# A change to a kernel

A Trainium2 kernel in raw Bass. Each change is traced through the code before it is run; then its result is given, and at the end why.

## The inputs

From the reference program:

~~~python
kernel_name = 'mk_decoder_postln_d1_seqx_r8_23e088'
~~~

The reference program's inputs, by name, type and shape:

~~~text
x: float32 [4, 256, 256]
itok_BxS_13_99985: int32 [4, 256]
ctx_2048: float32 [4, 256, 256]
L0_attn_Wq: float32 [256, 256]
L0_attn_bq: float32 [256]
L0_attn_Wk: float32 [256, 256]
L0_attn_bk: float32 [256]
L0_attn_Wv: float32 [256, 256]
L0_attn_bv: float32 [256]
L0_attn_Wo: float32 [256, 256]
L0_attn_bo: float32 [256]
L0_ffn_w_fc: float32 [1024, 256]
L0_ffn_w_proj: float32 [256, 1024]
~~~

## The kernel

This version passes the check below. Parts that the changes do not touch are left out, as marked.

~~~python
from contextlib import ExitStack
import numpy as np
import concourse.bass as bass
from concourse import mybir
F32 = mybir.dt.float32
I32 = mybir.dt.int32
U8 = mybir.dt.uint8
BF16 = mybir.dt.bfloat16
ALU = mybir.AluOpType
ACT = mybir.ActivationFunctionType
AX = mybir.AxisListType
P = 128
B, T, F = 4, 256, 256
HEADS, DH = 4, 64
E = 4
HID = 1024
ST = T // P
KT = F // P
OT = HID // P
VOCAB = 12500
PER_EXPERT = VOCAB // E
EPS = 1e-5
QBLK = 64
QMAX = 15
SHRINKS = [float(np.float32(s)) for s in np.linspace(0.4, 1.0, 16)]
NS = len(SHRINKS)
WCOLS = 2 * HID * F // P
FC_COLS = WCOLS // 2
CH = 640
CH_END = (1024, 512)
CH_MAX = max(CH, *CH_END)
NCH = B + 2
STARTS = [c * CH for c in range(B)] + [B * CH, B * CH + CH_END[0]]
WBLK = WCOLS // P
LAG = 2
RING = 3
ROUND = 1.5 * 2.0 ** 23
CANDS_A1, CANDS_M2, CANDS_M1, CANDS_E2 = 10, 11, 13, 10
FAR = 1000.0
EARLY_OT = (STARTS[-1] - FC_COLS) // F
assert STARTS[-1] + CH_END[1] == WCOLS and STARTS[-1] == FC_COLS + EARLY_OT * F and B * CH >= FC_COLS
def build_decoder(nc, x, tok, ctx_w, Wq, bq, Wk, bk, Wv, bv, Wo, bo, w_fc, w_proj, out):
    with ExitStack() as ctx:
        def sb(name, shape, dt=F32):
            return ctx.enter_context(nc.sbuf_tensor(name, shape, dt))
        def bank(name):
            return ctx.enter_context(nc.psum_tensor(name, [P, 512], F32))
        def sem(name):
            return ctx.enter_context(nc.semaphore(name))
# ... lines 50 to 57 left out
        ident = sb("ident", [P, P])
        shrink = sb("shrink", [P, NS])
        mhalf = sb("mhalf", [P, ST])
        eps_s = sb("eps_s", [P, ST])
        w_nat = sb("w_nat", [P, WCOLS])
        wT = sb("wT", [P, WBLK, P])
        wide = sb("wide", [P, B, OT * T])
        prob = wide[:, 0, :].rearrange("p (h s t) -> p h s t", h=HEADS, s=ST)
        probT = wide[:, 1, :].rearrange("p (h s t) -> p h s t", h=HEADS, s=ST)
# ... lines 67 to 93 left out
        rstd = sb("rstd", [P, 4, ST])
        base = sb("base", [P, CH_MAX // QBLK])
        amax = sb("amax", [P, CH_MAX // QBLK])
        rbase = sb("rbase", [P, CH_MAX // QBLK])
        a_n = sb("a_n", [P, CH_MAX])
        z_s = sb("z_s", [P, RING, CH_MAX], U8)
        g_s = sb("g_s", [P, RING, CH_MAX])
        e_s = sb("e_s", [P, RING, CH_MAX])
        errs = sb("errs", [P, NS, CH_MAX // QBLK])
        emin = sb("emin", [P, CH_MAX // QBLK])
        cand = sb("cand", [P, NS, CH_MAX // QBLK])
        best = sb("best", [P, CH_MAX // QBLK])
        scale = sb("scale", [P, CH_MAX // QBLK])
        rscale = sb("rscale", [P, CH_MAX // QBLK])
        t_w = sb("t_w", [P, CH_MAX])
        wq_nat = sb("wq_nat", [P, CH_MAX])
        relu_s = sb("relu_s", [P, 2, 2, T])
        r3 = sb("r3", [P, 2, ST, F])
        y_out = sb("y_out", [P, 2, ST, F])
        tr_ps, pt_ps, s0_ps, s1_ps = (bank(n) for n in ("tr_ps", "pt_ps", "s0_ps", "s1_ps"))
        a_ps, b_ps, h_ps, y_ps = (bank(n) for n in ("a_ps", "b_ps", "h_ps", "y_ps"))
        s_ps = (s0_ps, s1_ps)
        cx_ps = (h_ps, y_ps)
        f1_ps = (s0_ps, s1_ps, a_ps, b_ps)
        f2_ps = (h_ps, y_ps, tr_ps, pt_ps)
        def two(ps):
            return ps[:, :].rearrange("p (a t) -> p a t", a=2)
        per = dict(
            x_loaded=16, xT_ready=1, xT_sb=1, xb_ready=1,
            q_ready=1, q_sb=KT, k_ready=1, k_sb=KT, v_ready=1, v_sb=1,
            s_ready=HEADS, nmax_ready=HEADS, p_sb=HEADS * ST, pt_ready=HEADS, pt_sb=HEADS,
            f_ready=1, rinv_ready=1, f_sb=1, fT_ready=1, fT_sb=KT, o_ready=1, r1_ready=1,
            bst1=ST, mv1=ST, ve1=1, rstd1=1, x1_ready=ST, x1T_ready=1, x1T_sb=E,
            h_ready=1, tanh_ready=1, u_ready=1, p_ready=1, pm_ready=E, y_ready=1, r2_ready=1,
            bst2=ST, mv2=ST, ve2=1, rstd2=1, x2_ready=ST, x2T_ready=1, x2T_sb=1, x2_kept=16,
            f1_ready=OT // 2, relu_ready=OT // 2, h2_ready=OT // 2, f2_ready=1, r3_ready=1,
            bst3=ST, mv3=ST, ve3=1, rstd3=1, y_sb=ST, even_y_kept=16, odd_y_kept=16,
            amax_ready=1, base_ready=1, rbase_ready=1, ratio_ready=1, a_ready=1,
            z_ready=NS, g_ready=NS, e_ready=NS, err_ready=NS,
            emin_ready=1, ne_ready=1, cand_ready=1, best_ready=1, scale_ready=1, rscale_ready=1,
            tw_ready=1, tc_ready=1, qw_ready=1, deq_ready=1, ddq_ready=1, wq_ready=1,
            wT_ready=2, wT_sb=2,
        )
        S = {name: sem(name) for name in per}
        once = {name: sem(name) for name in (
            "wqk_loaded", "wvo_loaded", "b_loaded", "bo_loaded", "cx_loaded", "tok_loaded", "fc0_loaded", "fc1_loaded",
            "proj_loaded", "zero_ready", "ident_ready", "const_ready", "shrink_ready", "bqh_ready",
            "below_ready", "mask_ready", "cxT_ready", "cxT_sb")}
        primed = dict(r1_ready=1, x2T_sb=1, x2_kept=1, wT_ready=1, wT_sb=1,
                      wq_ready=1, relu_ready=OT // 2)
        def wait(eng, name, b, n):
            eng.wait_ge(S[name], b * per[name] + n + primed.get(name, 0))
        dve_tick = sb("dve_tick", [P, 4])
        pool_tick = sb("pool_tick", [P, NS])
        def slot(b, n):
            return n - 1 if n < 3 else 2 + b % 2
        y_kept = ("even_y_kept", "odd_y_kept")
        def width(c):
            return CH_END[c - B] if isinstance(c, int) and c >= B else CH
        def start(c):
            return STARTS[c] if isinstance(c, int) else c * CH
        def chunk(t, c):
            return t[:, bass.ds(start(c), width(c))]
        def blocks(t):
            return t.rearrange("p (n i) -> p n i", i=QBLK)
        def over(t, c):
            n = width(c) // QBLK
            return t[:, 0:n].unsqueeze(2).broadcast_to([P, n, QBLK])
        block = ctx.enter_context(nc.Block())
        @block.sync
        def _(sp):
            def load_x(b):
                sp.dma_start(x_nat[:, :, :].rearrange("p (a s) f -> p a s f", a=1),
                             x[bass.ds(b, 1), :, :].rearrange("a (s p) f -> p a s f", p=P)
                             ).then_inc(S["x_loaded"], 16)
            def reload_x(b):
                wait(sp, "xT_ready", b - 1, 1)
                wait(sp, "xb_ready", b - 1, 1)
                load_x(b)
            def keep_x2(b):
                wait(sp, "x2_ready", b, ST)
                sp.dma_start(x2_all[:, bass.ds(b, 1), :, :],
                             x2[:, :, :].rearrange("p (a s) f -> p a s f", a=1)).then_inc(S["x2_kept"], 16)
            def rows(w):
                return w.rearrange("(k p) n -> p k n", p=P)
            for name, n in primed.items():
                sp.sem_inc(S[name], n)
            load_x(0)
            half = FC_COLS // 2
            for c in range(2):
                sp.dma_start(w_nat[:, c * half:(c + 1) * half].rearrange("p (o i) -> p o i", i=F),
                             w_fc[c * HID // 2:(c + 1) * HID // 2, :].rearrange("(o p) i -> p o i", p=P)
                             ).then_inc(once[f"fc{c}_loaded"], 16)
                if c == 0:
                    sp.dma_start(wq_s[:, :, :], rows(Wq)).then_inc(once["wqk_loaded"], 16)
                    sp.dma_start(wk_s[:, :, :], rows(Wk)).then_inc(once["wqk_loaded"], 16)
                    for s, d in ((bq_s, bq), (bk_s, bk), (bv_s, bv)):
                        sp.dma_start(s[:, :], d.rearrange("(k p) -> p k", p=P), allow_slow_non_contiguous=True
                                     ).then_inc(once["b_loaded"], 16)
                    sp.dma_start(wv_s[:, :, :], rows(Wv)).then_inc(once["wvo_loaded"], 16)
                    sp.dma_start(bo_bc[:, :], bo.rearrange("(a f) -> a f", a=1).broadcast_to([P, F])
                                 ).then_inc(once["bo_loaded"], 16)
                    sp.dma_start(tok_bc[:, :], tok.rearrange("b t -> (b t)").rearrange("(a n) -> a n", a=1)
                                 .broadcast_to([P, B * T])).then_inc(once["tok_loaded"], 16)
                    sp.dma_start(cx_nat, ctx_w.rearrange("e (k p) d -> p e k d", p=P)
                                 ).then_inc(once["cx_loaded"], 16)
                    sp.dma_start(wo_s[:, :, :], rows(Wo)).then_inc(once["wvo_loaded"], 16)
            for d in range(KT):
                sp.dma_start(w_nat[:, FC_COLS:WCOLS].rearrange("p (o d j) -> p o d j", d=KT, j=P)[:, :, d, :],
                             w_proj[d * P:(d + 1) * P, :].rearrange("p (o j) -> p o j", j=P)
                             ).then_inc(once["proj_loaded"], 16)
            reload_x(1)
            with sp.Fori(0, B - 2) as b:
                reload_x(b + 2)
                keep_x2(b)
            keep_x2(B - 2)
            keep_x2(B - 1)
            with sp.Fori(0, B // 2) as i:
                for j in range(2):
                    b = i * 2 + j
                    wait(sp, "y_sb", b, ST)
                    sp.dma_start(out[bass.ds(b, 1), :, :].rearrange("a (s p) f -> p a s f", p=P),
                                 y_out[:, j:j + 1, :, :]).then_inc(S[y_kept[j]], 16)
            for j in range(2):
                wait(sp, y_kept[j], B // 2 - 1, 16)
        @block.gpsimd
        def _(pool):
            pool.memset(ident[:, :], 0.0).then_inc(once["zero_ready"], 1)
            pool.memset(mhalf[:, :], -0.5).then_inc(once["const_ready"], 1)
            pool.memset(eps_s[:, :], EPS).then_inc(once["const_ready"], 1)
            pool.wait_ge(once["zero_ready"], 1)
            pool.affine_select(out=ident[:, :], in_=ident[:, :], compare_op=ALU.not_equal, fill=1.0,
                               base=0, pattern=[[-1, P]], channel_multiplier=1).then_inc(once["ident_ready"], 1)
            pool.wait_ge(once["const_ready"], 2)
            def inv_std(b, n):
                i = slot(b, n)
                wait(pool, f"mv{n}", b, ST)
                pool.tensor_tensor(veps[:, i, :], mv[:, i, :, 1], eps_s[:, :], ALU.add).then_inc(S[f"ve{n}"], 1)
                wait(pool, f"ve{n}", b, 1)
                pool.tensor_tensor(rstd[:, i, :], veps[:, i, :], mhalf[:, :], ALU.pow
                                   ).then_inc(S[f"rstd{n}"], 1)
            def with_bias(b):
                wait(pool, "x_loaded", b, 16)
                wait(pool, "r1_ready", b, 0)
                pool.tensor_tensor(xb[:, :, :], x_nat[:, :, :],
                                   bo_bc[:, :].unsqueeze(1).broadcast_to([P, ST, F]), ALU.add
                                   ).then_inc(S["xb_ready"], 1)
            def candidates(c, k0, k1):
                for k in range(k0, k1):
                    if k == 0 or k >= RING:
                        if k == 0:
                            wait(pool, "a_ready", c, 1)
                        else:
                            wait(pool, "g_ready", c, k - RING + 1)
                        pool.tensor_tensor(pool_tick[:, k:k + 1], mhalf[:, 0:1], mhalf[:, 0:1], ALU.add)
                    pool.tensor_scalar(z_s[:, k % RING, 0:width(c)], a_n[:, 0:width(c)], -1.0 / SHRINKS[k],
                                       float(QMAX), ALU.mult, ALU.add).then_inc(S["z_ready"], 1)
            def dequantize(c, step):
                w = width(c)
                if step == 0:
                    wait(pool, "wT_ready", c, 0)
                    wait(pool, "qw_ready", c, 1)
                    pool.tensor_tensor(blocks(t_w[:, 0:w]), blocks(t_w[:, 0:w]), over(scale, c), ALU.mult
                                       ).then_inc(S["deq_ready"], 1)
                elif step == 1:
                    pool.wait_ge(once["const_ready"], 2)
                    wait(pool, "deq_ready", c, 1)
                    pool.tensor_tensor(t_w[:, 0:w], t_w[:, 0:w], chunk(w_nat, c), ALU.subtract
                                       ).then_inc(S["ddq_ready"], 1)
                else:
                    pool.wait_ge(once["const_ready"], 2)
                    wait(pool, "ddq_ready", c, 1)
                    pool.tensor_tensor(wq_nat[:, 0:w], t_w[:, 0:w], chunk(w_nat, c), ALU.add
                                       ).then_inc(S["wq_ready"], 1)
            def candidates_and_dequantize(c):
                candidates(c, 0, 3)
                dequantize(c - 1, 0)
                candidates(c, 3, 5)
                dequantize(c - 1, 1)
                candidates(c, 5, 7)
                dequantize(c - 1, 2)
            pool.wait_ge(once["bo_loaded"], 16)
            with_bias(0)
            candidates(0, 0, CANDS_A1)
            inv_std(0, 1)
            candidates(0, CANDS_A1, NS)
            with pool.Fori(0, B - 1) as b:
                with_bias(b + 1)
                candidates_and_dequantize(b + 1)
                candidates(b + 1, 7, CANDS_M2)
                inv_std(b, 2)
                candidates(b + 1, CANDS_M2, CANDS_M1)
                inv_std(b + 1, 1)
                candidates(b + 1, CANDS_M1, NS)
            candidates_and_dequantize(B)
            candidates(B, 7, CANDS_E2)
            inv_std(B - 1, 2)
            candidates(B, CANDS_E2, NS)
            candidates_and_dequantize(B + 1)
            candidates(B + 1, 7, NS)
            for b in range(B):
                inv_std(b, 3)
        @block.scalar
        def _(act):
            def absolute(c):
                wait(act, "ratio_ready", c, 1)
                act.activation(a_n[:, 0:width(c)], a_n[:, 0:width(c)], ACT.Abs).then_inc(S["a_ready"], 1)
            def squares(c, k0, k1):
                for k in range(k0, k1):
                    wait(act, "g_ready", c, k + 1)
                    if k >= RING:
                        wait(act, "err_ready", c, k - RING + 1)
                    act.activation(e_s[:, k % RING, 0:width(c)], g_s[:, k % RING, 0:width(c)], ACT.Square,
                                   bias=-QMAX * SHRINKS[k]).then_inc(S["e_ready"], 1)
            def copy_xT(b):
                wait(act, "xT_ready", b, 1)
                act.copy(xT[:, :, :], two(tr_ps)).then_inc(S["xT_sb"], 1)
            def copy_qk(b):
                wait(act, "q_ready", b, 1)
                for k in range(KT):
                    act.activation(qT[:, k, :], two(a_ps)[:, k, :], ACT.Identity, bias=bqh[:, k:k + 1],
                                   scale=0.5).then_inc(S["q_sb"], 1)
                wait(act, "k_ready", b, 1)
                for k in range(KT):
                    act.activation(kTs[:, k, :], two(b_ps)[:, k, :], ACT.Identity, bias=bk_s[:, k:k + 1]
                                   ).then_inc(S["k_sb"], 1)
            def copy_v(b):
                wait(act, "v_ready", b, 1)
                act.copy(v_s[:, :, :], two(pt_ps)).then_inc(S["v_sb"], 1)
            def exps(b, h):
                wait(act, "nmax_ready", b, h + 1)
                for s in range(ST):
                    act.activation(prob[:, h, s, :], two(s_ps[h % 2])[:, s, :], ACT.Exp,
                                   bias=nmax[:, h, s:s + 1], accum_out=rsum[:, h, s:s + 1]
                                   ).then_inc(S["p_sb"], 1)
            def copy_probT(b, h):
                wait(act, "pt_ready", b, h + 1)
                act.copy(probT[:, h, :, :], two(pt_ps)).then_inc(S["pt_sb"], 1)
            def copy_featT(b):
                wait(act, "fT_ready", b, 1)
                for k in range(KT):
                    act.activation(featT[:, k, :], two(tr_ps)[:, k, :], ACT.Identity, bias=bv_s[:, k:k + 1]
                                   ).then_inc(S["fT_sb"], 1)
            def tanh(b):
                wait(act, "h_ready", b, 1)
                act.activation(tanh_s[:, :, :], two(h_ps), ACT.Tanh, scale=0.5).then_inc(S["tanh_ready"], 1)
            def copy_x2T(b):
                wait(act, "x2T_ready", b, 1)
                act.copy(x2T[:, :, bass.ds(b * T, T)], two(tr_ps)).then_inc(S["x2T_sb"], 1)
            def copy_wT(c, i, ps):
                n = min(4, width(c) // P - 4 * i)
                at = (STARTS[c] // P if isinstance(c, int) else c * (CH // P)) + 4 * i
                wait(act, "wT_ready", c, i + 1)
                act.copy(wT[:, bass.ds(at, n), :], ps[:, 0:n * P].rearrange("p (j n) -> p j n", n=P)
                         ).then_inc(S["wT_sb"], 1)
            def copy_cxT(e):
                act.wait_ge(once["cxT_ready"], e + 1)
                act.copy(cxT[:, e, :, :], two(cx_ps[e % 2])).then_inc(once["cxT_sb"], 1)
# ... lines 352 to 376 left out
            with act.Fori(0, B - 1) as b:
# ... lines 378 to 391 left out
                exps(n, 3)
                copy_wT(b, 0, y_ps)
                squares(n, 5, 6)
                copy_probT(n, 2)
                copy_wT(b, 1, y_ps)
                squares(n, 6, 7)
                copy_probT(n, 3)
# ... lines 399 to 401 left out
                copy_x2T(b)
                squares(n, 12, NS)
            def hidden(b, between=()):
                for j in range(OT // 2):
                    wait(act, "f1_ready", b, j + 1)
                    act.activation(relu_s[:, j % 2, :, :], two(f1_ps[j]), ACT.Relu).then_inc(S["relu_ready"], 1)
                    for c, k in between[2 * j:2 * j + 1]:
                        squares(c, k, k + 1)
                    wait(act, "relu_ready", b, j + 1)
                    act.activation(h2T[:, b, 2 * j:2 * j + 2, :], relu_s[:, j % 2, :, :], ACT.Square
                                   ).then_inc(S["h2_ready"], 1)
                    for c, k in between[2 * j + 1:2 * j + 2]:
                        squares(c, k, k + 1)
            b = B - 1
            absolute(B)
            squares(B, 0, 4)
            tanh(b)
            copy_wT(b, 0, y_ps)
            copy_wT(b, 1, y_ps)
            squares(B, 4, CANDS_E2 - 1)
            hidden(0, [(B, CANDS_E2 - 1), (B, CANDS_E2)])
            copy_x2T(b)
            hidden(1, [(B, k) for k in range(CANDS_E2 + 1, CANDS_E2 + 5)])
            hidden(2, [(B, k) for k in range(CANDS_E2 + 5, NS)])
            absolute(B + 1)
            hidden(3, [(B + 1, k) for k in range(3)])
            squares(B + 1, 3, 10)
            copy_wT(B, 0, s0_ps)
            copy_wT(B, 1, s1_ps)
            squares(B + 1, 10, NS)
            copy_wT(B + 1, 0, s0_ps)
        @block.vector
        def _(dve):
            for k in range(NS):
                dve.memset(shrink[:, k:k + 1], SHRINKS[k]).then_inc(once["shrink_ready"], 1)
            def normalize_chunk(c):
                n, w = width(c) // QBLK, width(c)
                dve.tensor_reduce(amax[:, 0:n], blocks(chunk(w_nat, c)), AX.X, ALU.max,
                                  apply_absolute_value=True).then_inc(S["amax_ready"], 1)
                wait(dve, "amax_ready", c, 1)
                dve.tensor_scalar(base[:, 0:n], amax[:, 0:n], 1e-8, 1.0 / QMAX, ALU.max, ALU.mult
                                  ).then_inc(S["base_ready"], 1)
                wait(dve, "base_ready", c, 1)
                dve.reciprocal(rbase[:, 0:n], base[:, 0:n]).then_inc(S["rbase_ready"], 1)
                wait(dve, "rbase_ready", c, 1)
                dve.tensor_tensor(blocks(a_n[:, 0:w]), blocks(chunk(w_nat, c)), over(rbase, c),
                                  ALU.mult).then_inc(S["ratio_ready"], 1)
            def candidates(c, k0, k1):
                w = width(c)
                for k in range(k0, k1):
                    if k == 0:
                        wait(dve, "a_ready", c, 1)
                    wait(dve, "z_ready", c, k + 1)
                    if k >= RING:
                        wait(dve, "e_ready", c, k - RING + 1)
                    dve.scalar_tensor_tensor(g_s[:, k % RING, 0:w], z_s[:, k % RING, 0:w], SHRINKS[k],
                                             a_n[:, 0:w], ALU.mult, ALU.add).then_inc(S["g_ready"], 1)
                    if k >= LAG:
                        sum_errors(c, k - LAG)
            def sum_errors(c, k):
                n, w = width(c) // QBLK, width(c)
                wait(dve, "e_ready", c, k + 1)
                dve.tensor_reduce(errs[:, k, 0:n], blocks(e_s[:, k % RING, 0:w]), AX.X, ALU.add
                                  ).then_inc(S["err_ready"], 1)
            def choose_scale(c):
                for k in range(NS - LAG, NS):
                    sum_errors(c, k)
                n, w = width(c) // QBLK, width(c)
                wait(dve, "err_ready", c, NS)
                dve.tensor_reduce(emin[:, 0:n], errs[:, :, 0:n].rearrange("p k n -> p n k"), AX.X, ALU.min
                                  ).then_inc(S["emin_ready"], 1)
                wait(dve, "emin_ready", c, 1)
                dve.tensor_tensor(cand[:, :, 0:n], errs[:, :, 0:n],
                                  emin[:, 0:n].unsqueeze(1).broadcast_to([P, NS, n]), ALU.not_equal
                                  ).then_inc(S["ne_ready"], 1)
                wait(dve, "ne_ready", c, 1)
                dve.scalar_tensor_tensor(cand[:, :, 0:n], cand[:, :, 0:n], FAR,
                                         shrink[:, :].unsqueeze(2).broadcast_to([P, NS, n]), ALU.mult, ALU.add
                                         ).then_inc(S["cand_ready"], 1)
                wait(dve, "cand_ready", c, 1)
                dve.tensor_reduce(best[:, 0:n], cand[:, :, 0:n].rearrange("p k n -> p n k"), AX.X, ALU.min
                                  ).then_inc(S["best_ready"], 1)
                wait(dve, "best_ready", c, 1)
                dve.tensor_tensor(scale[:, 0:n], best[:, 0:n], base[:, 0:n], ALU.mult
                                  ).then_inc(S["scale_ready"], 1)
                wait(dve, "scale_ready", c, 1)
                dve.reciprocal(rscale[:, 0:n], scale[:, 0:n]).then_inc(S["rscale_ready"], 1)
            def quantize(c):
                n, w = width(c) // QBLK, width(c)
                wait(dve, "rscale_ready", c, 1)
                wait(dve, "wq_ready", c, 0)
                dve.tensor_tensor(blocks(t_w[:, 0:w]), blocks(chunk(w_nat, c)), over(rscale, c), ALU.mult
                                  ).then_inc(S["tw_ready"], 1)
                wait(dve, "tw_ready", c, 1)
                dve.tensor_scalar(t_w[:, 0:w], t_w[:, 0:w], float(QMAX), -float(QMAX), ALU.min, ALU.max
                                  ).then_inc(S["tc_ready"], 1)
                wait(dve, "tc_ready", c, 1)
                dve.tensor_scalar(t_w[:, 0:w], t_w[:, 0:w], ROUND, -ROUND, ALU.add, ALU.add
                                  ).then_inc(S["qw_ready"], 1)
            def maxima(b, h):
                wait(dve, "s_ready", b, h + 1)
                dve.tensor_reduce(nmax[:, h, :], two(s_ps[h % 2]), AX.X, ALU.max, negate=True
                                  ).then_inc(S["nmax_ready"], 1)
            def inverse_sums(b):
                wait(dve, "p_sb", b, HEADS * ST)
                dve.reciprocal(rinv[:, :, :], rsum[:, :, :]).then_inc(S["rinv_ready"], 1)
            def features(b):
                wait(dve, "f_ready", b, 1)
                wait(dve, "rinv_ready", b, 1)
                for s in range(ST):
                    ins = dve.tensor_tensor(
                        feat[:, s, :].rearrange("p (h d) -> p h d", d=DH),
                        two(a_ps)[:, s, :].rearrange("p (h d) -> p h d", d=DH),
                        rinv[:, :, s].unsqueeze(2).broadcast_to([P, HEADS, DH]), ALU.mult)
                ins.then_inc(S["f_sb"], 1)
            def statistics(b, src, n):
                for s in range(ST):
                    dve.bn_stats(bst[:, slot(b, n), s, :], src[:, s, :]).then_inc(S[f"bst{n}"], 1)
                wait(dve, f"bst{n}", b, ST)
                dve.memset(dve_tick[:, slot(b, n):slot(b, n) + 1], 0.0)
                for s in range(ST):
                    dve.bn_aggr(mv[:, slot(b, n), s, :], bst[:, slot(b, n), s, :]).then_inc(S[f"mv{n}"], 1)
            def normalized(b, dst, src, n, done):
                wait(dve, f"rstd{n}", b, 1)
                i = slot(b, n)
                for s in range(ST):
                    dve.tensor_scalar(dst[:, s, :], src[:, s, :], mv[:, i, s, 0:1], rstd[:, i, s:s + 1],
                                      ALU.subtract, ALU.mult).then_inc(S[done], 1)
            def residual1(b):
                wait(dve, "o_ready", b, 1)
                wait(dve, "xb_ready", b, 1)
                dve.tensor_tensor(r1[:, :, :], two(b_ps), xb[:, :, :], ALU.add).then_inc(S["r1_ready"], 1)
                wait(dve, "r1_ready", b, 1)
                statistics(b, r1, 1)
            def masked(dst, src, b, done):
                for e in range(E):
                    dve.tensor_tensor(dst[:, e, :, :], src,
                                      mask[:, e, bass.ds(b * T, T)].unsqueeze(1).broadcast_to([P, KT, T]),
                                      ALU.mult).then_inc(S[done], 1)
            def expert_inputs(b):
                wait(dve, "x1T_ready", b, 1)
                masked(x1T, two(tr_ps), b, "x1T_sb")
            def gate(b):
                wait(dve, "tanh_ready", b, 1)
                dve.scalar_tensor_tensor(u_s[:, :, :], tanh_s[:, :, :], 1.0, two(h_ps), ALU.add, ALU.mult
                                         ).then_inc(S["u_ready"], 1)
                wait(dve, "u_ready", b, 1)
                dve.scalar_tensor_tensor(p_s[:, :, :], u_s[:, :, :], 0.5, two(h_ps), ALU.mult, ALU.mult
                                         ).then_inc(S["p_ready"], 1)
                wait(dve, "p_ready", b, 1)
                masked(pm, p_s[:, :, :], b, "pm_ready")
            def residual2(b):
                wait(dve, "y_ready", b, 1)
                dve.tensor_tensor(r2[:, :, :], two(y_ps), x1[:, :, :], ALU.add).then_inc(S["r2_ready"], 1)
                wait(dve, "r2_ready", b, 1)
                statistics(b, r2, 2)
            def second_norm(b):
                wait(dve, "x2_kept", b, 0)
                normalized(b, x2, r2, 2, "x2_ready")
            def masks():
                dve.wait_ge(once["tok_loaded"], 16)
                for dst, op, edge in ((mask[:, 0, :], ALU.is_lt, 1), (below[:, 0, :], ALU.is_lt, 2),
                                      (below[:, 1, :], ALU.is_lt, 3), (mask[:, 3, :], ALU.is_ge, 3)):
                    dve.tensor_scalar(dst, tok_bc[:, :], float(edge * PER_EXPERT), None, op
                                      ).then_inc(once["below_ready"], 1)
                dve.wait_ge(once["below_ready"], 4)
                dve.tensor_tensor(mask[:, 1, :], below[:, 0, :], mask[:, 0, :], ALU.subtract
                                  ).then_inc(once["mask_ready"], 1)
                dve.tensor_tensor(mask[:, 2, :], below[:, 1, :], below[:, 0, :], ALU.subtract
                                  ).then_inc(once["mask_ready"], 1)
            dve.wait_ge(once["shrink_ready"], NS)
            dve.wait_ge(once["fc0_loaded"], 16)
            normalize_chunk(0)
            dve.wait_ge(once["b_loaded"], 48)
            dve.tensor_scalar(bqh[:, :], bq_s[:, :], 0.5, None, ALU.mult).then_inc(once["bqh_ready"], 1)
            candidates(0, 0, 3)
            maxima(0, 0)
# ... lines 579 to 586 left out
            candidates(0, 7, 9)
            residual1(0)
            candidates(0, 9, 10)
            normalized(0, x1, r1, 1, "x1_ready")
            candidates(0, 10, NS)
            choose_scale(0)
            dve.wait_ge(once["mask_ready"], 2)
            dve.wait_ge(once["fc1_loaded"], 16)
            dve.wait_ge(once["proj_loaded"], 32)
            with dve.Fori(0, B - 1) as b:
                n = b + 1
                normalize_chunk(n)
                quantize(b)
                expert_inputs(b)
                candidates(n, 0, 2)
                maxima(n, 0)
                maxima(n, 1)
                candidates(n, 2, 4)
                maxima(n, 2)
                candidates(n, 4, 5)
                maxima(n, 3)
                candidates(n, 5, 6)
                gate(b)
                candidates(n, 6, 9)
                inverse_sums(n)
                features(n)
                candidates(n, 9, 10)
                residual2(b)
                candidates(n, 10, 11)
                second_norm(b)
                candidates(n, 11, 12)
                residual1(n)
                candidates(n, 12, 13)
                normalized(n, x1, r1, 1, "x1_ready")
                candidates(n, 13, NS)
                choose_scale(n)
            b = B - 1
            normalize_chunk(B)
            quantize(B - 1)
            expert_inputs(b)
            candidates(B, 0, 4)
            gate(b)
            candidates(B, 4, CANDS_E2 - 1)
            residual2(b)
            candidates(B, CANDS_E2 - 1, CANDS_E2)
            second_norm(b)
            candidates(B, CANDS_E2, NS)
            choose_scale(B)
            normalize_chunk(B + 1)
            quantize(B)
            candidates(B + 1, 0, NS)
            choose_scale(B + 1)
            quantize(B + 1)
            c, w = B + 1, width(B + 1)
            wait(dve, "qw_ready", c, 1)
            dve.tensor_tensor(blocks(t_w[:, 0:w]), blocks(t_w[:, 0:w]), over(scale, c), ALU.mult
                              ).then_inc(S["deq_ready"], 1)
            wait(dve, "deq_ready", c, 1)
            dve.tensor_tensor(t_w[:, 0:w], t_w[:, 0:w], chunk(w_nat, c), ALU.subtract
                              ).then_inc(S["ddq_ready"], 1)
            wait(dve, "ddq_ready", c, 1)
            wait(dve, "wT_ready", c, 0)
            dve.tensor_tensor(wq_nat[:, 0:w], t_w[:, 0:w], chunk(w_nat, c), ALU.add
                              ).then_inc(S["wq_ready"], 1)
            def residual3(b):
                wait(dve, "f2_ready", b, 1)
                if b >= 2:
                    wait(dve, "y_sb", b - 2, ST)
                dve.tensor_tensor(r3[:, b % 2, :, :], two(f2_ps[b]), x2_all[:, b, :, :], ALU.add
                                  ).then_inc(S["r3_ready"], 1)
                wait(dve, "r3_ready", b, 1)
                statistics(b, r3[:, b % 2, :, :], 3)
            def third_norm(b):
                if b >= 2:
                    wait(dve, y_kept[b % 2], b // 2 - 1, 16)
                normalized(b, y_out[:, b % 2, :, :], r3[:, b % 2, :, :], 3, "y_sb")
# ... lines 663 to 669 left out
        def _(pe):
            def turn(ps, src, done):
                for k in range(KT):
                    for s in range(ST):
                        ins = pe.transpose(ps[:, k * T + s * P:k * T + (s + 1) * P],
                                           src[:, s, k * P:(k + 1) * P], ident[:, :])
                ins.then_inc(done, 1)
            def project(ps, wgt, src, done):
                for m in range(KT):
                    for k in range(KT):
                        ins = pe.matmul(two(ps)[:, m, :], wgt[:, k, m * P:(m + 1) * P], src[:, k, :],
                                        start=(k == 0), stop=(k == KT - 1))
                ins.then_inc(done, 1)
            def project_rows(ps, src, wgt, done):
                for s in range(ST):
                    for k in range(KT):
                        ins = pe.matmul(two(ps)[:, s, :], src[:, k, s * P:(s + 1) * P], wgt[:, k, :],
                                        start=(k == 0), stop=(k == KT - 1))
                ins.then_inc(done, 1)
            def turn_x(b):
                wait(pe, "x_loaded", b, 16)
                if not (isinstance(b, int) and b == 0):
                    wait(pe, "x2T_sb", b - 1, 0)
                turn(tr_ps, x_nat, S["xT_ready"])
            def qkv(b):
                wait(pe, "xT_sb", b, 1)
                project(a_ps, wq_s, xT, S["q_ready"])
                project(b_ps, wk_s, xT, S["k_ready"])
                if isinstance(b, int) and b == 0:
                    pe.wait_ge(once["wvo_loaded"], 32)
                project_rows(pt_ps, xT, wv_s, S["v_ready"])
            def scores(b, h):
                if h == 0:
                    wait(pe, "q_sb", b, KT)
                    wait(pe, "k_sb", b, KT)
                if h >= 2:
                    wait(pe, "p_sb", b, ST * (h - 1))
                lo = h % 2 * DH
                for s in range(ST):
                    ins = pe.matmul(two(s_ps[h % 2])[:, s, :], qT[lo:lo + DH, h // 2, s * P:(s + 1) * P],
                                    kTs[lo:lo + DH, h // 2, :], start=True, stop=True)
                ins.then_inc(S["s_ready"], 1)
            def turn_probs(b, h):
                wait(pe, "p_sb", b, ST * (h + 1))
                if h == 0:
                    wait(pe, "v_sb", b, 1)
                else:
                    wait(pe, "pt_sb", b, h)
                turn(pt_ps, prob[:, h, :, :], S["pt_ready"])
            def mix(b, h):
                wait(pe, "pt_sb", b, h + 1)
                for s in range(ST):
                    for k in range(ST):
                        ins = pe.matmul(two(a_ps)[:, s, h * DH:(h + 1) * DH],
                                        probT[:, h, k, s * P:(s + 1) * P],
                                        v_s[:, k, h * DH:(h + 1) * DH], start=(k == 0), stop=(k == ST - 1))
                if h == HEADS - 1:
                    ins.then_inc(S["f_ready"], 1)
            def turn_feat(b):
                wait(pe, "f_sb", b, 1)
                turn(tr_ps, feat, S["fT_ready"])
            def project_out(b):
                wait(pe, "fT_sb", b, KT)
                project_rows(b_ps, featT, wo_s, S["o_ready"])
            def turn_x1(b):
                wait(pe, "x1_ready", b, ST)
                turn(tr_ps, x1, S["x1T_ready"])
            def experts_in(b, m):
                for e in range(E):
                    if m == 0:
                        wait(pe, "x1T_sb", b, e + 1)
                    for k in range(KT):
                        ins = pe.matmul(two(h_ps)[:, m, :], cxT[:, e, k, m * P:(m + 1) * P],
                                        x1T[:, e, k, :], start=(e == 0 and k == 0),
                                        stop=(e == E - 1 and k == KT - 1))
                if m == KT - 1:
                    ins.then_inc(S["h_ready"], 1)
            def experts_out(b, s):
                for e in range(E):
                    if s == 0:
                        wait(pe, "pm_ready", b, e + 1)
                    for k in range(KT):
                        ins = pe.matmul(two(y_ps)[:, s, :], pm[:, e, k, s * P:(s + 1) * P],
                                        cxT[:, e, k, :], start=(e == 0 and k == 0),
                                        stop=(e == E - 1 and k == KT - 1))
                if s == ST - 1:
                    ins.then_inc(S["y_ready"], 1)
            def turn_x2(b):
                wait(pe, "x2_ready", b, ST)
                turn(tr_ps, x2, S["x2T_ready"])
            def turn_w(c, i, ps):
                n = min(4, width(c) // P - 4 * i)
                if i == 0:
                    wait(pe, "wq_ready", c, 1)
                elif ps is y_ps:
                    wait(pe, "wT_sb", c, 1)
                for j in range(n):
                    at = (4 * i + j) * P
                    ins = pe.transpose(ps[:, j * P:(j + 1) * P], wq_nat[:, at:at + P], ident[:, :])
                ins.then_inc(S["wT_ready"], 1)
            def turn_cx(e):
                if e >= 2:
                    pe.wait_ge(once["cxT_sb"], e - 1)
                turn(cx_ps[e % 2], cx_nat[:, e, :, :], once["cxT_ready"])
# ... lines 774 to 783 left out
            scores(0, 2)
            mix(0, 0)
            turn_probs(0, 1)
            scores(0, 3)
            mix(0, 1)
            turn_cx(2)
            turn_cx(3)
            turn_probs(0, 2)
            mix(0, 2)
            turn_probs(0, 3)
            mix(0, 3)
            turn_feat(0)
            project_out(0)
            pe.wait_ge(once["cxT_sb"], E)
            with pe.Fori(0, B - 1) as b:
# ... lines 799 to 806 left out
                scores(n, 2)
                scores(n, 3)
                experts_in(b, 1)
                mix(n, 0)
                turn_probs(n, 1)
                turn_w(b, 0, y_ps)
                mix(n, 1)
                turn_probs(n, 2)
                turn_w(b, 1, y_ps)
                mix(n, 2)
                turn_probs(n, 3)
                wait(pe, "wT_sb", b, 2)
                experts_out(b, 0)
                mix(n, 3)
                experts_out(b, 1)
                turn_feat(n)
                project_out(n)
                turn_x2(b)
            def mlp_in(b):
                for j in range(OT // 2):
                    wait(pe, "relu_ready", b, j + 1 - OT // 2)
                    for i in range(2):
                        o = 2 * j + i
                        for k in range(KT):
                            ins = pe.matmul(two(f1_ps[j])[:, i, :], wT[:, o * KT + k, :],
                                            x2T[:, k, b * T:(b + 1) * T], start=(k == 0), stop=(k == KT - 1))
                    ins.then_inc(S["f1_ready"], 1)
            def mlp_out(b, o0, o1):
                for s in range(ST):
                    for o in range(o0, o1):
                        if s == 0 and o % 2 == 0:
                            wait(pe, "h2_ready", b, o // 2 + 1)
                        ins = pe.matmul(f2_ps[b][:, s * F:(s + 1) * F], h2T[:, b, o, s * P:(s + 1) * P],
                                        wT[:, (OT + o) * KT:(OT + o + 1) * KT, :],
                                        start=(o == 0 and s == 0), stop=(o == OT - 1 and s == ST - 1))
                if o1 == OT:
                    ins.then_inc(S["f2_ready"], 1)
            b = B - 1
# ... lines 845 to 847 left out
            experts_in(b, 1)
            turn_w(b, 0, y_ps)
            turn_w(b, 1, y_ps)
            wait(pe, "wT_sb", b, 2)
            experts_out(b, 0)
            experts_out(b, 1)
            mlp_in(0)
            turn_x2(b)
            mlp_in(1)
            mlp_in(2)
            wait(pe, "x2T_sb", b, 1)
            mlp_in(3)
            wait(pe, "relu_ready", B - 1, OT // 2 - 3)
            turn_w(B, 0, s0_ps)
            wait(pe, "relu_ready", B - 1, OT // 2 - 2)
            turn_w(B, 1, s1_ps)
            wait(pe, "wT_sb", B, 2)
            wait(pe, "r2_ready", B - 1, 1)
            for b in range(B):
                mlp_out(b, 0, EARLY_OT)
            turn_w(B + 1, 0, s0_ps)
            wait(pe, "wT_sb", B + 1, 1)
            for b in range(B):
                mlp_out(b, EARLY_OT, OT)
_INS = ["x", "itok_BxS_13_99985", "ctx_2048", "L0_attn_Wq", "L0_attn_bq", "L0_attn_Wk", "L0_attn_bk",
        "L0_attn_Wv", "L0_attn_bv", "L0_attn_Wo", "L0_attn_bo", "L0_ffn_w_fc", "L0_ffn_w_proj"]
def kernel(**inputs):
    import concourse.bacc as bacc
    from concourse.bass_utils import run_bass_kernel_spmd
    nc = bacc.Bacc("TRN2", target_bir_lowering=False, num_devices=1)
    arrays, args = {}, []
    for name in _INS:
        a = np.ascontiguousarray(inputs[name])
        arrays[f"in_{name}_dram"] = a
        args.append(nc.dram_tensor(f"in_{name}_dram", a.shape, mybir.dt.from_np(a.dtype), kind="ExternalInput").ap())
    out = nc.dram_tensor("out_dram", (B, T, F), F32, kind="ExternalOutput").ap()
    build_decoder(nc, *args, out)
    r = run_bass_kernel_spmd(nc, [arrays], core_ids=[0])
    return r.results[0]["out_dram"]
~~~

## The check

Each version is built for the chip and then run in the instruction-level simulator with its race detector on. The run must end, and the outputs must be finite and agree with the reference within bounds. A version can fail by a data race, a semaphore race, a deadlock, NaN or inf, wrong values, a read of memory that it has not written, or a refusal by the build. The simulator fills memory that was never written with NaN and refuses most reads of bytes that still belong to an earlier tile.

## Change 1, to the kernel above

~~~diff
--- before.py
+++ after.py
@@ -27,13 +27,15 @@
 WCOLS = 2 * HID * F // P
 FC_COLS = WCOLS // 2
 CH = 640
-CH_END = (1024, 512)
+CH_END = (768, 768)
 CH_MAX = max(CH, *CH_END)
 NCH = B + 2
 STARTS = [c * CH for c in range(B)] + [B * CH, B * CH + CH_END[0]]
 WBLK = WCOLS // P
 LAG = 2
-RING = 3
+RING = 4
+BY_POOL = (3, 6, 9, 12)
+AHEAD = 2
 ROUND = 1.5 * 2.0 ** 23
 CANDS_A1, CANDS_M2, CANDS_M1, CANDS_E2 = 10, 11, 13, 10
 FAR = 1000.0
@@ -129,7 +131,8 @@
             f1_ready=OT // 2, relu_ready=OT // 2, h2_ready=OT // 2, f2_ready=1, r3_ready=1,
             bst3=ST, mv3=ST, ve3=1, rstd3=1, y_sb=ST, even_y_kept=16, odd_y_kept=16,
             amax_ready=1, base_ready=1, rbase_ready=1, ratio_ready=1, a_ready=1,
-            z_ready=NS, g_ready=NS, e_ready=NS, err_ready=NS,
+            z_ready=NS, g_ready=NS - len(BY_POOL), zs_ready=len(BY_POOL), pool_g_ready=len(BY_POOL),
+            e_ready=NS, err_ready=NS,
             emin_ready=1, ne_ready=1, cand_ready=1, best_ready=1, scale_ready=1, rscale_ready=1,
             tw_ready=1, tc_ready=1, qw_ready=1, deq_ready=1, ddq_ready=1, wq_ready=1,
             wT_ready=2, wT_sb=2,
@@ -143,6 +146,13 @@
                       wq_ready=1, relu_ready=OT // 2)
         def wait(eng, name, b, n):
             eng.wait_ge(S[name], b * per[name] + n + primed.get(name, 0))
+        def before(k):
+            return sum(j < k for j in BY_POOL)
+        def wait_for_g(eng, c, k):
+            if k in BY_POOL:
+                wait(eng, "pool_g_ready", c, before(k) + 1)
+            else:
+                wait(eng, "g_ready", c, k + 1 - before(k))
         dve_tick = sb("dve_tick", [P, 4])
         pool_tick = sb("pool_tick", [P, NS])
         def slot(b, n):
@@ -150,6 +160,8 @@
         y_kept = ("even_y_kept", "odd_y_kept")
         def width(c):
             return CH_END[c - B] if isinstance(c, int) and c >= B else CH
+        def turns(c):
+            return -(-width(c) // (4 * P))
         def start(c):
             return STARTS[c] if isinstance(c, int) else c * CH
         def chunk(t, c):
@@ -243,19 +255,33 @@
                     if k == 0 or k >= RING:
                         if k == 0:
                             wait(pool, "a_ready", c, 1)
+                        elif k - RING in BY_POOL:
+                            wait(pool, "zs_ready", c, before(k - RING) + 1)
                         else:
-                            wait(pool, "g_ready", c, k - RING + 1)
+                            wait_for_g(pool, c, k - RING)
                         pool.tensor_tensor(pool_tick[:, k:k + 1], mhalf[:, 0:1], mhalf[:, 0:1], ALU.add)
                     pool.tensor_scalar(z_s[:, k % RING, 0:width(c)], a_n[:, 0:width(c)], -1.0 / SHRINKS[k],
                                        float(QMAX), ALU.mult, ALU.add).then_inc(S["z_ready"], 1)
+                    if k - 1 in BY_POOL:
+                        add_a(c, k - 1)
+            def add_a(c, k):
+                w = width(c)
+                wait(pool, "zs_ready", c, before(k) + 1)
+                pool.tensor_tensor(g_s[:, k % RING, 0:w], g_s[:, k % RING, 0:w], a_n[:, 0:w], ALU.add
+                                   ).then_inc(S["pool_g_ready"], 1)
             def dequantize(c, step):
                 w = width(c)
                 if step == 0:
+                    pool.wait_ge(once["const_ready"], 2)
+                    wait(pool, "rscale_ready", c, 1)
+                    pool.tensor_tensor(blocks(t_w[:, 0:w]), blocks(chunk(w_nat, c)), over(rscale, c), ALU.mult
+                                       ).then_inc(S["tw_ready"], 1)
+                elif step == 1:
                     wait(pool, "wT_ready", c, 0)
                     wait(pool, "qw_ready", c, 1)
                     pool.tensor_tensor(blocks(t_w[:, 0:w]), blocks(t_w[:, 0:w]), over(scale, c), ALU.mult
                                        ).then_inc(S["deq_ready"], 1)
-                elif step == 1:
+                elif step == 2:
                     pool.wait_ge(once["const_ready"], 2)
                     wait(pool, "deq_ready", c, 1)
                     pool.tensor_tensor(t_w[:, 0:w], t_w[:, 0:w], chunk(w_nat, c), ALU.subtract
@@ -266,12 +292,15 @@
                     pool.tensor_tensor(wq_nat[:, 0:w], t_w[:, 0:w], chunk(w_nat, c), ALU.add
                                        ).then_inc(S["wq_ready"], 1)
             def candidates_and_dequantize(c):
-                candidates(c, 0, 3)
+                wait(pool, "wq_ready", c - 1, 0)
+                candidates(c, 0, 1)
                 dequantize(c - 1, 0)
-                candidates(c, 3, 5)
+                candidates(c, 1, 4)
                 dequantize(c - 1, 1)
+                candidates(c, 4, 5)
+                dequantize(c - 1, 2)
                 candidates(c, 5, 7)
-                dequantize(c - 1, 2)
+                dequantize(c - 1, 3)
             pool.wait_ge(once["bo_loaded"], 16)
             with_bias(0)
             candidates(0, 0, CANDS_A1)
@@ -299,12 +328,20 @@
                 wait(act, "ratio_ready", c, 1)
                 act.activation(a_n[:, 0:width(c)], a_n[:, 0:width(c)], ACT.Abs).then_inc(S["a_ready"], 1)
             def squares(c, k0, k1):
+                w = width(c)
                 for k in range(k0, k1):
-                    wait(act, "g_ready", c, k + 1)
+                    j = k + AHEAD
+                    if j in BY_POOL:
+                        wait(act, "z_ready", c, j + 1)
+                        if j >= RING:
+                            wait(act, "e_ready", c, j - RING + 1)
+                        act.activation(g_s[:, j % RING, 0:w], z_s[:, j % RING, 0:w], ACT.Identity,
+                                       scale=SHRINKS[j], bias=-QMAX * SHRINKS[j]).then_inc(S["zs_ready"], 1)
+                    wait_for_g(act, c, k)
                     if k >= RING:
                         wait(act, "err_ready", c, k - RING + 1)
-                    act.activation(e_s[:, k % RING, 0:width(c)], g_s[:, k % RING, 0:width(c)], ACT.Square,
-                                   bias=-QMAX * SHRINKS[k]).then_inc(S["e_ready"], 1)
+                    act.activation(e_s[:, k % RING, 0:w], g_s[:, k % RING, 0:w], ACT.Square,
+                                   bias=0.0 if k in BY_POOL else -QMAX * SHRINKS[k]).then_inc(S["e_ready"], 1)
             def copy_xT(b):
                 wait(act, "xT_ready", b, 1)
                 act.copy(xT[:, :, :], two(tr_ps)).then_inc(S["xT_sb"], 1)
@@ -426,10 +463,11 @@
             absolute(B + 1)
             hidden(3, [(B + 1, k) for k in range(3)])
             squares(B + 1, 3, 10)
-            copy_wT(B, 0, s0_ps)
-            copy_wT(B, 1, s1_ps)
+            for i in range(turns(B)):
+                copy_wT(B, i, f1_ps[i])
             squares(B + 1, 10, NS)
-            copy_wT(B + 1, 0, s0_ps)
+            for i in range(turns(B + 1)):
+                copy_wT(B + 1, i, f1_ps[i])
         @block.vector
         def _(dve):
             for k in range(NS):
@@ -451,11 +489,12 @@
                 for k in range(k0, k1):
                     if k == 0:
                         wait(dve, "a_ready", c, 1)
-                    wait(dve, "z_ready", c, k + 1)
-                    if k >= RING:
-                        wait(dve, "e_ready", c, k - RING + 1)
-                    dve.scalar_tensor_tensor(g_s[:, k % RING, 0:w], z_s[:, k % RING, 0:w], SHRINKS[k],
-                                             a_n[:, 0:w], ALU.mult, ALU.add).then_inc(S["g_ready"], 1)
+                    if k not in BY_POOL:
+                        wait(dve, "z_ready", c, k + 1)
+                        if k >= RING:
+                            wait(dve, "e_ready", c, k - RING + 1)
+                        dve.scalar_tensor_tensor(g_s[:, k % RING, 0:w], z_s[:, k % RING, 0:w], SHRINKS[k],
+                                                 a_n[:, 0:w], ALU.mult, ALU.add).then_inc(S["g_ready"], 1)
                     if k >= LAG:
                         sum_errors(c, k - LAG)
             def sum_errors(c, k):
@@ -487,11 +526,7 @@
                 wait(dve, "scale_ready", c, 1)
                 dve.reciprocal(rscale[:, 0:n], scale[:, 0:n]).then_inc(S["rscale_ready"], 1)
             def quantize(c):
-                n, w = width(c) // QBLK, width(c)
-                wait(dve, "rscale_ready", c, 1)
-                wait(dve, "wq_ready", c, 0)
-                dve.tensor_tensor(blocks(t_w[:, 0:w]), blocks(chunk(w_nat, c)), over(rscale, c), ALU.mult
-                                  ).then_inc(S["tw_ready"], 1)
+                w = width(c)
                 wait(dve, "tw_ready", c, 1)
                 dve.tensor_scalar(t_w[:, 0:w], t_w[:, 0:w], float(QMAX), -float(QMAX), ALU.min, ALU.max
                                   ).then_inc(S["tc_ready"], 1)
@@ -596,11 +631,11 @@
             with dve.Fori(0, B - 1) as b:
                 n = b + 1
                 normalize_chunk(n)
-                quantize(b)
                 expert_inputs(b)
                 candidates(n, 0, 2)
                 maxima(n, 0)
                 maxima(n, 1)
+                quantize(b)
                 candidates(n, 2, 4)
                 maxima(n, 2)
                 candidates(n, 4, 5)
@@ -622,9 +657,10 @@
                 choose_scale(n)
             b = B - 1
             normalize_chunk(B)
+            expert_inputs(b)
+            candidates(B, 0, 2)
             quantize(B - 1)
-            expert_inputs(b)
-            candidates(B, 0, 4)
+            candidates(B, 2, 4)
             gate(b)
             candidates(B, 4, CANDS_E2 - 1)
             residual2(b)
@@ -633,11 +669,16 @@
             candidates(B, CANDS_E2, NS)
             choose_scale(B)
             normalize_chunk(B + 1)
+            candidates(B + 1, 0, 2)
             quantize(B)
-            candidates(B + 1, 0, NS)
+            candidates(B + 1, 2, NS)
             choose_scale(B + 1)
-            quantize(B + 1)
             c, w = B + 1, width(B + 1)
+            wait(dve, "rscale_ready", c, 1)
+            wait(dve, "wq_ready", c, 0)
+            dve.tensor_tensor(blocks(t_w[:, 0:w]), blocks(chunk(w_nat, c)), over(rscale, c), ALU.mult
+                              ).then_inc(S["tw_ready"], 1)
+            quantize(c)
             wait(dve, "qw_ready", c, 1)
             dve.tensor_tensor(blocks(t_w[:, 0:w]), blocks(t_w[:, 0:w]), over(scale, c), ALU.mult
                               ).then_inc(S["deq_ready"], 1)
@@ -816,8 +857,8 @@
                 mix(n, 2)
                 turn_probs(n, 3)
                 wait(pe, "wT_sb", b, 2)
+                mix(n, 3)
                 experts_out(b, 0)
-                mix(n, 3)
                 experts_out(b, 1)
                 turn_feat(n)
                 project_out(n)
@@ -857,16 +898,16 @@
             mlp_in(2)
             wait(pe, "x2T_sb", b, 1)
             mlp_in(3)
-            wait(pe, "relu_ready", B - 1, OT // 2 - 3)
-            turn_w(B, 0, s0_ps)
-            wait(pe, "relu_ready", B - 1, OT // 2 - 2)
-            turn_w(B, 1, s1_ps)
-            wait(pe, "wT_sb", B, 2)
+            for i in range(turns(B)):
+                wait(pe, "relu_ready", B - 1, i + 1)
+                turn_w(B, i, f1_ps[i])
+            wait(pe, "wT_sb", B, turns(B))
             wait(pe, "r2_ready", B - 1, 1)
             for b in range(B):
                 mlp_out(b, 0, EARLY_OT)
-            turn_w(B + 1, 0, s0_ps)
-            wait(pe, "wT_sb", B + 1, 1)
+            for i in range(turns(B + 1)):
+                turn_w(B + 1, i, f1_ps[i])
+            wait(pe, "wT_sb", B + 1, turns(B + 1))
             for b in range(B):
                 mlp_out(b, EARLY_OT, OT)
 _INS = ["x", "itok_BxS_13_99985", "ctx_2048", "L0_attn_Wq", "L0_attn_bq", "L0_attn_Wk", "L0_attn_bk",
~~~

### Trace

1. Hunks in order.
 - Constants: `CH_END` (768, 768), `RING = 4`, `BY_POOL = (3, 6, 9, 12)`, `AHEAD = 2`.
 - `per`: `g_ready` becomes 12 per chunk; new `zs_ready` and `pool_g_ready`, 4 each.
 - Helpers `before`, `wait_for_g`, `turns`.
 - Pool: new slot waits for `z_s`, `add_a` on `g_s`, and a four-step `dequantize` whose step 0 writes `t_w`.
 - ACT: `squares` also writes `g_s` from `z_s`; the last `copy_wT` calls loop over `f1_ps`.
 - DVE: skips g for `BY_POOL`; `quantize` loses its first multiply and moves later; the tail does that multiply for chunk B+1.
 - PE: `mix(n, 3)` moves before `experts_out(b, 0)`; the last turns loop.

2. Shapes. WCOLS = 4096 and FC_COLS = 2048. STARTS ends 2560, 3328, and 3328 + 768 = 4096. EARLY_OT = (3328 - 2048)/256 = 5, so the assertion holds. `z_s` takes 4·768 = 3072 bytes against 3·1024, and `g_s` and `e_s` keep 12288; the other CH_MAX buffers shrink. There is no space question.

3. Do the wT blocks and counts still match? Chunk B has 6 blocks: turn 0 does 20-23, turn 1 does 24-25. Chunk B+1 does 26-29 and 30-31. Each chunk makes 2 increments, as `wT_ready=2` says. The first `mlp_out` reaches block (8+4)·2+1 = 25, covered by `wait(pe, "wT_sb", B, turns(B))`. The second reads 26-31 after the B+1 wait. At o = 5, `h2_ready` was awaited at o = 4 (value for j = 2, holding o 4 and 5), and o = 6 waits again.

4. Banks of those turns. `relu_ready` waits at B-1 are i+1 = 1 and 2, the same values as OT//2-3 and OT//2-2. They free s0_ps and s1_ps from `hidden(3)`. Chunk B+1 reuses both banks after both chunk-B copies. Copies read s0 while PE writes s1: different banks, which the Trainium skill (PSUM page) allows.

5. Is `z_s` safe with four slots? z(k) overwrites z(k-4). For k = 7, 10, 13 the old reader is ACT, and the code waits `zs_ready` at 1, 2, 3. Otherwise it waits g: k = 4 waits g(0), count 1; k = 8 waits g(4), count 5 - 1 = 4; k = 15 waits g(11), count 12 - 3 = 9. These match DVE's increments with 3, 6, 9, 12 skipped. For k = 0..3 the old slots are 12..15 of the previous chunk. `a_ready` follows `ratio_ready`, which DVE issues after every `sum_errors` of that chunk, so all readers ended.

6. `g_s` in order for j = 6: ACT waits `z_ready` 7 and `e_ready` 3, meaning square(2), the old reader of slot 2, is complete. It writes, increments zs to 2. Pool waits zs 2, adds `a_n` in place, increments `pool_g_ready` to 2. ACT's square(6) waits that 2. For DVE's g(10), `e_ready` 7 covers square(6). For j = 3 in a later chunk, square(15) was summed before `absolute`. `a_n` is rewritten only after DVE summed e(12), which follows `add_a(12)`. No unordered pair remains here.

7. `e_s`: square k waits `err_ready` k-3, which covers sum k-4, the slot's reader. DVE performs sum k-4 at index k-2, before g(k).

8. Values: ACT gives s·z - 15s, Pool adds a, and the square's bias is 0.0 for these k. That equals g - 15s elsewhere up to rounding. All 16 errors still form. Identity with uint8 input and immediate scale and bias is an ordinary ACTIVATE; Pool's operands lie in SBUF.

9. `t_w` after the multiply moved. For c = 1 the Pool wait is 0 + 0 + 1 = 1, the primed value; for c = 5 it is 5, meaning chunks 0..3 are done, so the `t_w` reader of chunk c-2 ended. Step 0 waits `rscale_ready`; DVE quantizes after `tw_ready`; step 1 waits `qw_ready`. Next `choose_scale` overwrites `rscale` after DVE met `tw_ready`. It overwrites `scale` after z(5) and later, which Pool issues behind its `deq_ready` wait in step 2. Step 3's `wq_nat` write is behind the `wT_ready` wait in step 1. In the tail, DVE's `wq_ready` wait for B+1 is 6, so chunk B finished and the two writers of `tw_ready` are ordered.

10. Can the loop deadlock near its head? Pool does z0, step 0, z1..z3, then waits `qw_ready`. DVE needs z0, z1, then maxima 0 and 1, then `quantize(b)`. Those maxima need ACT's copies of q and k; lines 378-391 are left out. In the passing version g(2) came after `maxima(n, 1)`, so squares from 2 on must follow those copies there. Square(1) now also needs z(3), which Pool issues before step 1 without a slot wait. Square(3) needs add_a(3), after z(4) and step 1, which need only g(0) and the quantize. No loop closes.

11. Middle: square(4) needs z(6), which needs g(2). `copy_wT(b, 0)` needs step 3, behind z(5), z(6) and add_a(3); the last uses zs(3) from square(1)'s trip. Square(6) needs add_a(6) after z(7), which needs zs(3). None depends on `mix(n, 3)`, so PE's moved `mix` gets `pt_sb` 4. `experts_out` then needs `pm` from `gate(b)`, which precedes `features(n)` on DVE.

12. Later: square(7) needs z(9), hence g(5). add_a(9) follows z(10), before `inv_std(b, 2)`, and needs zs(9) from square(7)'s trip, itself needing g(7), before `residual2`. Square(10) needs z(12), after that `inv_std` but before `inv_std(b + 1, 1)`; it needs g(8). DVE's sum(10) before `normalized` is therefore served.

13. Chunk 0 and chunk B place an inv_std after z(9), so add_a(9) follows `residual1(0)` or `residual2(3)`. DVE sums only to e(6) before either residual, and e(7) needs just z(9). Old square(9) also needed g(9), issued after the residual, so hidden ACT placement already allows it. In chunk B, ACT's `tanh` follows square(3), which needs add_a(3) and `quantize(B-1)`, both before `gate`. `hidden(0)`'s square(9) follows `mlp_in(0)`, which PE issues before its x2 wait, so `turn_x2` is reached.

14. Chunk B+1: square(2) needs g(2) after `quantize(B)`; Pool's step 1 needs chunk B-1's turns only. `turn_w(B)` gets wq from step 3, and ACT copies it after square(9), whose add_a(9) does not need PE. The chain drains.

15. Forecast: no fault found. The riskiest access is Pool's in-place add on `g_s`, ordered by `wait(pool, "zs_ready", c, before(k) + 1)` and released to ACT by `pool_g_ready`. Remaining doubt lies in the ACT and PE lines left out.

Verdict before the run: it passes the check (chance of passing: 88 in 100).

### Result

The version passed the check.

## Why change 1 passed

A near version read memory that it had not written, or went out of bounds:

~~~text
RuntimeError: Attempt to read data for sbuf tensor wT (id: 24) accessed memory that's uninitialized
~~~

From that version to this one:

~~~diff
--- before.py
+++ after.py
@@ -161,4 +161,6 @@
         def width(c):
             return CH_END[c - B] if isinstance(c, int) and c >= B else CH
+        def turns(c):
+            return -(-width(c) // (4 * P))
         def start(c):
             return STARTS[c] if isinstance(c, int) else c * CH
@@ -462,8 +464,9 @@
             hidden(3, [(B + 1, k) for k in range(3)])
             squares(B + 1, 3, 10)
-            copy_wT(B, 0, s0_ps)
-            copy_wT(B, 1, s1_ps)
+            for i in range(turns(B)):
+                copy_wT(B, i, f1_ps[i])
             squares(B + 1, 10, NS)
-            copy_wT(B + 1, 0, s0_ps)
+            for i in range(turns(B + 1)):
+                copy_wT(B + 1, i, f1_ps[i])
         @block.vector
         def _(dve):
@@ -896,14 +899,14 @@
             wait(pe, "x2T_sb", b, 1)
             mlp_in(3)
-            wait(pe, "relu_ready", B - 1, OT // 2 - 3)
-            turn_w(B, 0, s0_ps)
-            wait(pe, "relu_ready", B - 1, OT // 2 - 2)
-            turn_w(B, 1, s1_ps)
-            wait(pe, "wT_sb", B, 2)
+            for i in range(turns(B)):
+                wait(pe, "relu_ready", B - 1, i + 1)
+                turn_w(B, i, f1_ps[i])
+            wait(pe, "wT_sb", B, turns(B))
             wait(pe, "r2_ready", B - 1, 1)
             for b in range(B):
                 mlp_out(b, 0, EARLY_OT)
-            turn_w(B + 1, 0, s0_ps)
-            wait(pe, "wT_sb", B + 1, 1)
+            for i in range(turns(B + 1)):
+                turn_w(B + 1, i, f1_ps[i])
+            wait(pe, "wT_sb", B + 1, turns(B + 1))
             for b in range(B):
                 mlp_out(b, EARLY_OT, OT)
~~~

The easiest break is the last pair of `wT` blocks. `CH_END = (768, 768)` gives chunk B+1 six blocks from 3328 / 128 = 26, so 26 to 31, while `n = min(4, width(c) // P - 4 * i)` lets one turn cover at most four. `turns(c)` returns 2 for 768, so `for i in range(turns(B + 1))` writes 26-29 and then 30-31, and PE waits `wait(pe, "wT_sb", B + 1, turns(B + 1))` before the second `mlp_out`.

The near version, which differs only in the printed hunks, turns and copies chunk B+1 once. Blocks 30 and 31 are then never written. `mlp_out(b, EARLY_OT, OT)` at o = 7 reads `wT[:, (OT + o) * KT:(OT + o + 1) * KT, :]`, which is 30 and 31. The message names `wT` as uninitialized but no instruction; that matmul is the likely reader. The original `CH_END = (1024, 512)` needed only one turn for its last chunk: four blocks, 28-31.

The deciding rule, that every block read must first be written, comes from the code's indices and the check's message. The added `g_s` hand-offs also hold: `zs_ready`, then `pool_g_ready`, orders ACT, Pool and ACT again.

On a chip. No chip run of this version is shown, and a pass in the simulator leaves that open.

The trace in hindsight. The forecast was right. Step 3 decided it: it counted blocks 26-29 and 30-31 and two increments, the place where the near version broke.

Three small overstatements, harmless to the result:
- Step 10: "which need only g(0) and the quantize". Step 1 of `dequantize` also has `wait(pool, "wT_ready", c, 0)`, met by the preceding chunk's turns.
- Step 13: "e(7) needs just z(9)". That trip also waits g(7), `e_ready` 6 and `err_ready` 4.
- Step 14: "needs chunk B-1's turns only". It also waits `qw_ready` for chunk B.

Steps 10, 11 and 13 leaned on left-out ACT and PE lines; the run ending without deadlock in the simulator settles that doubt there.

To carry over. When a change resizes chunks that are handled four blocks per turn, recount the turns from the new width, and check that the copies and the waits before the last reader cover every block it reads.
